# A change to a kernel

A Trainium2 kernel in raw Bass. Each change is traced through the code before it is run; then its result is given, and at the end why.

## The inputs

From the reference program:

~~~python
kernel_name = 'mk_gnn_ffn_d1_gnn_r8_17f448'
~~~

The reference program's inputs, by name, type and shape:

~~~text
x: float32 [6250, 256]
src: int32 [206250]
dst: int32 [206250]
edge_attr_64: float32 [206250, 64]
L0_gnn_Wq: float32 [256, 256]
L0_gnn_bq: float32 [256]
L0_gnn_Wk: float32 [256, 256]
L0_gnn_bk: float32 [256]
L0_gnn_Wv: float32 [256, 256]
L0_gnn_bv: float32 [256]
L0_gnn_We: float32 [256, 64]
L0_gnn_Wskip: float32 [256, 256]
L0_gnn_bskip: float32 [256]
L0_gnn_Wbeta: float32 [1, 768]
L0_gnn_ln1_g: float32 [256]
L0_gnn_ln1_b: float32 [256]
L0_gnn_ln2_g: float32 [256]
L0_gnn_ln2_b: float32 [256]
L0_gnn_W1: float32 [1024, 256]
L0_gnn_b1: float32 [1024]
L0_gnn_W2: float32 [256, 1024]
L0_gnn_b2: float32 [256]
L0_ffn_sW1: float32 [256, 256]
L0_ffn_sb1: float32 [256]
L0_ffn_sW2: float32 [256, 128]
L0_ffn_sb2: float32 [128]
L0_ffn_sW3: float32 [128, 256]
L0_ffn_sb3: float32 [256]
L0_ffn_eW1: float32 [4, 256, 128]
L0_ffn_eb1: float32 [4, 128]
L0_ffn_eW2: float32 [4, 128, 64]
L0_ffn_eb2: float32 [4, 64]
L0_ffn_eW3: float32 [4, 64, 256]
L0_ffn_eb3: float32 [4, 256]
L0_ffn_gW: float32 [256, 4]
L0_ffn_gb: float32 [4]
~~~

## The kernel

This version passes the check below. Parts that the changes do not touch are left out, as marked.

~~~python
from contextlib import ExitStack
import numpy as np
import concourse.bass as bass
from concourse import mybir
F32 = mybir.dt.float32
I32 = mybir.dt.int32
U32 = mybir.dt.uint32
ALU = mybir.AluOpType
ACT = mybir.ActivationFunctionType
AX = mybir.AxisListType
P = 128
BIG = 1.0e30
FLOOR = 1.0e29
LN_EPS = 1e-5
def mean_and_var(dve, ch, stats, mean, var, n):
    ch.step(dve.tensor_tensor(mean[:, :], stats[:, :, 1], stats[:, :, 4], ALU.subtract))
    ch.step(dve.tensor_tensor(var[:, :], mean[:, :], mean[:, :], ALU.mult))
    ch.step(dve.scalar_tensor_tensor(out=var[:, :], in0=var[:, :], scalar=n / 4.0, in1=stats[:, :, 2], op0=ALU.mult, op1=ALU.add))
    ch.step(dve.tensor_tensor(var[:, :], var[:, :], stats[:, :, 5], ALU.add))
    ch.step(dve.tensor_scalar(var[:, :], var[:, :], 1.0 / n, None, ALU.mult))
    ch.step(dve.tensor_tensor(mean[:, :], stats[:, :, 1], stats[:, :, 4], ALU.add))
    ch.step(dve.tensor_scalar(mean[:, :], mean[:, :], 0.5, None, ALU.mult))
def build(nc, a, out):
    N = out.shape[0]
    D = a["x"].shape[1]
# ... lines 26 to 29 left out
    DE = a["edge_attr"].shape[1]
    GN = P // H
    GB = P // GN
    NG = NB * GB
    T = a["tiles"]
    CH = T * P
    E = a["edges"]
# ... lines 37 to 39 left out
    SCALE = 1.0 / float(np.sqrt(C))
    SLOTS = 4
# ... lines 42 to 48 left out
    NO = 2 * NG
    OW = CH // 2
    TO = T // 2
    HP = P // 2
    SW = OW + HP
    KB = SW // P
    HR = P // C
    assert T == 5 and KB * P == SW and DE == HP
    KV = 2 * D
    FP = KV + DE
    ZW = D + DE
    K3 = DE + GN
    BC = -(-(NO + 1) // P)
    SKIP = float(1 << 17)
# ... lines 63 to 66 left out
    src_d = nc.dram_tensor("src_front", [HP + a["src"].shape[0]], I32, kind="Internal").ap()
    bk_d = nc.dram_tensor("bk_row", [D], F32, kind="Internal").ap()
    bound_d = nc.dram_tensor("bounds", [BC * P], I32, kind="Internal").ap()
# ... lines 70 to 74 left out
    top = ExitStack()
    def sem(name):
        return top.enter_context(nc.semaphore(name))
# ... lines 78 to 80 left out
        def step(self, ins):
            self.n += 1
            ins.then_inc(self.sem, 1)
            self.eng.wait_ge(self.sem, self.base + self.n)
    with top:
        def sbt(stack, name, shape, dt=F32):
            return stack.enter_context(nc.sbuf_tensor(name, shape, dt))
        def pst(stack, name, shape, dt=F32):
            return stack.enter_context(nc.psum_tensor(name, shape, dt))
# ... lines 90 to 96 stand in the diff
            seln = sbt(mid, "seln", [P, GN])
            selh = sbt(mid, "selh", [P, H])
            hmask = sbt(mid, "hmask", [P, HR])
# ... lines 100 to 102 left out
            lenb = sbt(mid, "lenb", [P, NO + 2 * GB])
            posb = sbt(mid, "posb", [P, 2 * KB])
            sel_ready = sem("sel_ready")
            with ExitStack() as s1:
# ... lines 107 to 122 left out
                firsts = sbt(s1, "firsts", [P, NCH], I32)
# ... lines 124 to 127 left out
                rowi = sbt(s1, "rowi", [P, BC], I32)
                drow = sbt(s1, "drow", [P, BC, P], I32)
                cnt2 = sbt(s1, "cnt2", [P, BC])
                starti = sbt(s1, "starti", [P, BC], I32)
                srow = sbt(s1, "srow", [1, BC * P], I32)
                brow = sbt(s1, "brow", [P, NO + 1], I32)
                browf = sbt(s1, "browf", [P, NO + 1])
                srowf = sbt(s1, "srowf", [1, BC * P])
                lens = sbt(s1, "lens", [1, NO])
# ... lines 137 to 157 left out
                with nc.Block() as block:
                    @block.sync
                    def _(sp):
# ... lines 161 to 163 left out
                        sp.dma_start(bk_d.rearrange("(d o) -> d o", o=1), a["W3"][:, DE:DE + 1]).then_inc(bk_stored, 16)
# ... lines 165 to 170 left out
                        sp.dma_start(src_d[HP:], a["src"]).then_inc(src_stored, 16)
                        sp.dma_start(src_d[0:HP], a["src"][0:HP]).then_inc(src_stored, 16)
# ... lines 173 to 175 left out
                        for c in range(KD):
                            sp.dma_start(WeP[c * DE:(c + 1) * DE, :, c * C:(c + 1) * C],
# ... lines 178 to 188 left out
                        sp.dma_start(brow[:, :], bound_d[0:NO + 1].partition_broadcast(P)).then_inc(bounds_landed, 16)
# ... lines 190 to 207 left out
                    def _(pool):
                        pool.memset(ident[:, :], 0.0).then_inc(consts_ready, 1)
                        pool.iota(rowi[:, :], pattern=[[ON * P, BC]], base=0, channel_multiplier=ON).then_inc(bval_ready, 1)
                        pool.wait_ge(consts_ready, 1)
                        pool.affine_select(out=ident[:, :], in_=ident[:, :], compare_op=ALU.not_equal, fill=1.0,
# ... lines 213 to 215 left out
                        for c in range(BC):
                            pool.indirect_dma_start(
                                out=drow[:, c, :], out_offset=None, in_=dst_rows,
                                in_offset=bass.IndirectOffsetOnAxis(ap=rowi[:, c:c + 1], axis=0),
# ... lines 220 to 240 left out
                        chp.step(pool.iota(nid[:, 0:NG], pattern=[[GN, NG]], base=-DE, channel_multiplier=1,
# ... lines 242 to 256 left out
                        chp.step(pool.tensor_scalar(posb[:, :], posb[:, :], 0.5, SKIP, ALU.add, ALU.mult))
                        pool.sem_inc(sel_ready, 1)
# ... lines 259 to 264 left out
                    def _(dve):
# ... lines 266 to 270 left out
                        def count_rows(c):
                            ch.step(dve.tensor_scalar(hits[:, :], firsts[:, :], bval[:, c:c + 1], 0.0, ALU.is_lt, ALU.add,
# ... lines 273 to 283 left out
                        ch.step(dve.tensor_scalar(cnt[:, :], cnt[:, :], -1.0, 0.0, ALU.add, ALU.max))
                        ch.step(dve.tensor_copy(rowi[:, :], cnt[:, :]))
                        dve.sem_inc(rowi_ready, 1)
                        dve.wait_ge(tiles_seen, NB)
                        mean_and_var(dve, ch, stats, mean, var, D)
                        dve.sem_inc(stats_done, 1)
# ... lines 290 to 297 left out
                        def rows_out(i):
                            if i >= 2:
                                dve.wait_ge(kv_stored[i % 2], 16 * (i // 2))
                            for j in range(W7):
                                n = i * W7 + j
                                dve.wait_ge(kv_filled, n + 1)
                                dve.tensor_tensor(kvs[i % 2][:, j, :], pkv[n % 3][:, :], bkv[:, :], ALU.add).then_inc(kv_emptied, 1)
# ... lines 305 to 309 left out
                        for c in range(BC):
                            ch.step(dve.tensor_scalar(hits2[:, :], drow[:, c, :], bval[:, c:c + 1], 0.0, ALU.is_lt, ALU.add,
                                                      accum_out=cnt2[:, c:c + 1]))
                        ch.step(dve.scalar_tensor_tensor(out=cnt[:, :], in0=cnt[:, :], scalar=float(P), in1=cnt2[:, :],
                                                         op0=ALU.mult, op1=ALU.add))
                        dve.tensor_copy(starti[:, :], cnt[:, :]).then_inc(start_ready, 1)
                        dve.wait_ge(bias_landed, 32)
                        for i in range(N7):
                            rows_out(i)
                            if i + 2 < N7:
                                normalize(i + 2)
                            if i == 0:
                                dve.wait_ge(bounds_landed, 32)
                                ch.step(dve.tensor_copy(srowf[:, :], srow[:, :]))
                                ch.step(dve.tensor_sub(lens[:, :], srowf[:, 1:NO + 1], srowf[:, 0:NO]))
                                ch.step(dve.tensor_reduce(mlen[:, :], lens[:, :], AX.X, ALU.max))
                                ch.step(dve.tensor_scalar(passes[:, :], mlen[:, :], 1.0, None, ALU.max))
                                ch.step(dve.tensor_scalar(offs[:, 0:NO], srowf[:, 0:NO], float(E), None, ALU.min))
                                ch.step(dve.tensor_copy(browf[:, :], brow[:, :]))
                                ch.step(dve.tensor_sub(lenb[:, 0:NO], browf[:, 1:NO + 1], browf[:, 0:NO]))
                                ch.step(dve.tensor_scalar(lenb[:, 0:NO], lenb[:, 0:NO], SKIP, None, ALU.mult))
                    @block.scalar
                    def _(act):
                        ch = Chain(act, "act1")
                        act.wait_ge(wv_landed, 16)
                        for f in range(KD):
                            act.wait_ge(tp_filled, f + 1)
                            act.activation(Wkv[:, f, 0:D], tp[f % 2][:, 0:D], ACT.Copy).then_inc(tp_emptied, 1)
# ... lines 338 to 342 left out
                        def transposed(i, j):
                            n = WKT + i * W7 + j
                            act.wait_ge(tp_filled, n + 1)
                            act.activation(xT[i % 2][:, :, j * P:(j + 1) * P], tp[n % 2][:, 0:KD * P].rearrange(
                                "p (k n) -> p k n", n=P), ACT.Copy).then_inc(tp_emptied, 1)
                        for j in range(W7):
                            transposed(0, j)
                        for i in range(N7):
                            if i >= 2:
                                act.wait_ge(q_stored[i % 2], 16 * (i // 2 + (i % 2 == 0)))
                            for n, (h0, w) in enumerate(q_steps):
# ... lines 354 to 362 left out
                    def _(pe):
                        pe.wait_ge(consts_ready, 2)
                        pe.wait_ge(wq_landed, 48)
                        for f in range(KD):
                            for o in range(KD):
                                t = pe.transpose(tp[f % 2][:, o * P:(o + 1) * P], Wk[:, o, f * P:(f + 1) * P], ident[:, :])
                            t.then_inc(tp_filled, 1)
                        def transpose_rows(i, j):
# ... lines 371 to 373 left out
                            for c in range(KD):
                                t = pe.transpose(tp[n % 2][:, c * P:(c + 1) * P], xs[i % 2][:, j, c * P:(c + 1) * P], ident[:, :])
# ... lines 376 to 386 left out
                        for i in range(N7):
                            for n, (h0, w) in enumerate(q_steps):
# ... lines 389 to 399 left out
                                if i + 1 < N7:
                                    transpose_rows(i + 1, j)
# ... lines 402 to 408 stand in the diff
                qh = [sbt(s2, f"qh{i}", [P, KD, HP // ON, KD, C]) for i in range(2)]
                Pw = sbt(s2, "Pw", [P, SW])
                PT = sbt(s2, "PT", [P, KB, P])
                Zs = sbt(s2, "Zs", [P, ZW])
                outT = sbt(s2, "outT", [P, KD, 2, HP])
                zeaT = sbt(s2, "zeaT", [P, HR, 2, HP])
                nM = sbt(s2, "nM", [P, NB, GB])
                nMo = sbt(s2, "nMo", [P, GB])
                nMn = sbt(s2, "nMn", [P, GB])
                nmx = sbt(s2, "nmx", [P, GB])
                dM = sbt(s2, "dM", [P, GB])
                corr = sbt(s2, "corr", [P, GB])
                lsum = sbt(s2, "lsum", [P, GB])
                cdiag = sbt(s2, "cdiag", [P, GB, GN])
                ldiag = sbt(s2, "ldiag", [P, GB, GN])
                We = sbt(s2, "We", [P, KD, DE])
                Utmp = sbt(s2, "Utmp", [P, H, CW])
                ring = [pst(s2, f"ring{i}", [P, 4 * P]) for i in range(2)]
                pS = pst(s2, "pS", [P, 4 * P])
                pPT = pst(s2, "pPT", [P, 4 * P])
                pZ = pst(s2, "pZ", [P, 4 * P])
                pZv = pst(s2, "pZv", [P, 4 * P])
                pZe = pst(s2, "pZe", [P, 4 * P])
                pM = pst(s2, "pM", [P, 4 * P])
                HB = GB // 2
                PAIRS = [(t, min(t + 2, T)) for t in range(0, T, 2)]
                RB = len(PAIRS) * GB
                RING0 = 2 * len(PAIRS)
                assert RB % 2 == 0 and GB == 2 * SLOTS and len(PAIRS) == KB
# ... lines 438 to 447 stand in the diff
                neq_done, pass_ready = sem("neq_done"), sem("pass_ready")
                ring_filled, ring_emptied = sem("ring_filled"), sem("ring_emptied")
# ... lines 450 to 456 left out
                def long_loop(eng):
                    longest = eng.value_load(passes[0:1, 0:1], min_val=1, max_val=E)
                    return longest, eng.Fori(0, longest, OW)
                def blocks_done(eng, longest):
                    return eng.snap(((longest + (OW - 1)) // OW) * NB)
                with nc.Block() as block:
# ... lines 463 to 472 stand in the diff
                                cols = slice(o * OW, (o + 1) * OW)
                                sp.dma_start(F3[s][DE:K3, cols].bitcast(I32), a["dst"][bass.ds(at, OW)].partition_broadcast(GN)
                                             ).then_inc(f3_landed[s], 16)
                                sp.dma_start(F3[s][0:DE, cols], a["edge_attrT"][:, bass.ds(at, OW)]).then_inc(f3_landed[s], 16)
                        def load_q(half, first):
                            sp.dma_start(qb[half][:, :, :], q_v[:, :, bass.ds(first, HP)]).then_inc(qb_landed[half], 16)
                        def starts(first, n):
                            _, at = nc.values_load_multi_w_load_instructions(
# ... lines 481 to 494 stand in the diff
                            sp.wait_ge(pass_ready, ps + 1)
                            sp.sem_inc(load_turns, 1)
                            with sp.Fori(0, NB) as b:
# ... lines 498 to 504 stand in the diff
                                    k = 2 * (j % HB)
# ... lines 506 to 515 stand in the diff
                        def gather(j):
                            s = j % SLOTS
                            for t in range(T):
                                col = t if t < KB else t + 1
                                pool.indirect_dma_start(
                                    out=F[s][:, t, 0:KV], out_offset=None, in_=kv_d,
                                    in_offset=bass.IndirectOffsetOnAxis(ap=srcg[j % GB][:, col:col + 1], axis=0),
# ... lines 523 to 525 left out
                        for j in range(2):
                            pool.wait_ge(idx_ready, j + 1)
                            gather(j)
                        longest, loop = long_loop(pool)
                        with loop as e0:
                            ps = e0 // OW
                            with pool.Fori(0, NB) as b:
                                it = pool.snap(ps * NB + b)
                                for j in range(GB):
                                    pool.wait_ge(slot_free, it * GB + (j + 3))
                                    pool.sem_inc(gather_turns, 1)
                                    pool.wait_ge(idx_ready, it * GB + (j + 3))
                                    pool.sem_inc(gather_turns, 1)
                                    gather(j + 2)
# ... lines 540 to 545 stand in the diff
                        dve.memset(pZv[:, :], 0.0).then_inc(blank, 1)
                        for s in range(SLOTS):
                            dve.memset(F[s][:, :, 0:KV], 0.0).then_inc(blank, 1)
                        dve.memset(pZe[0:DE, :], 0.0).then_inc(blank, 1)
                        dve.memset(outT[:, :, :, :], 0.0).then_inc(blank, 1)
                        dve.memset(zeaT[:, :, :, :], 0.0).then_inc(blank, 1)
                        for i in range(2):
                            dve.memset(qh[i][:, :, :, :, :], 0.0).then_inc(blank, 1)
                        ch.step(dve.memset(cdiag[:, :, :], 0.0))
# ... lines 555 to 576 stand in the diff
                            dve.tensor_scalar(F3[j][DE:K3, :], F3[j][DE:K3, :].bitcast(I32), nid[DE:K3, c], None,
                                              ALU.not_equal).then_inc(neq_done, 1)
                        def maximum(j, value):
                            dve.wait_ge(s_done, value)
                            ch.step(dve.tensor_reduce(nmx[:, j:j + 1], pS[:, 0:SW], AX.X, ALU.max, negate=True))
                            dve.tensor_tensor(nMn[:, j:j + 1], nmx[:, j:j + 1], nMo[:, j:j + 1], ALU.min).then_inc(max_done, 1)
                        def pt_out(value):
                            dve.wait_ge(pt_filled, value)
                            dve.tensor_copy(PT[:, :, :], pPT[:, 0:SW].rearrange("p (t r) -> p t r", r=P)).then_inc(pt_emptied, 1)
                        def spread(half, value):
                            dve.wait_ge(qb_landed[half], value)
# ... lines 588 to 592 left out
                        def halves_out(half, value):
                            dve.wait_ge(zt_filled, value)
                            for h in range(HR):
                                rows = slice(h * C, (h + 1) * C)
                                dve.tensor_copy(outT[rows, :, half, :].rearrange("p c (x n) -> p c x n", n=ON),
                                                pZv[rows, :].rearrange("p (x c h n) -> p c x h n", c=KD, h=HR, n=ON)[:, :, :, h, :])
                            for c in range(KD):
                                m = dve.tensor_copy(zeaT[c * DE:(c + 1) * DE, :, half, :].rearrange("p h (x n) -> p x h n", n=ON),
                                                    pZe[0:DE, :].rearrange("p (x c h n) -> p c x h n", c=KD, h=HR, n=ON)[:, c, :, :, :])
                            m.then_inc(copied, 1)
                        def merge(block, value):
                            dve.wait_ge(proj_done, value)
                            Ub = U[:, block, :].rearrange("p a (h c) -> p (a h) c", c=CW)
                            ch.step(dve.tensor_tensor(Utmp[:, :, :], Ub,
                                                      pM[:, H * CW:H * CW + H][:, :, None].to_broadcast([P, H, CW]), ALU.mult))
                            ch.step(dve.tensor_tensor(Ub, Utmp[:, :, :],
                                                      pM[:, 0:H * CW].rearrange("p (h c) -> p h c", c=CW), ALU.add))
                            dve.sem_inc(merged, 1)
# ... lines 611 to 616 left out
                        for j in range(2):
                            neq(j, slice(j, j + 1), F3N)
# ... lines 619 to 623 left out
                        with loop as e0:
                            ps = e0 // OW
                            pbase = ps * (NB * BATCH + 4)
                            with dve.Fori(0, NB) as b:
# ... lines 628 to 632 left out
                                for j in range(GB):
                                    neq((j + 2) % SLOTS, bass.ds(b * GB + (j + 2), 1), it * (2 * F3N) + F3N * ((j + 2) // SLOTS + 1))
                                    if j == GB - 1:
                                        dve.wait_ge(p_done, it * GB + GB)
                                        ch.step(diagonal(ldiag, lsum))
                                        dve.wait_ge(max_done, it * GB + GB)
                                        dve.tensor_sub(dM[:, :], nMn[:, :], nMo[:, :]).then_inc(dM_done, 1)
# ... lines 640 to 648 stand in the diff
                                    if j == 0:
                                        halves_out(1, it * GB + 1)
                                    if j == HB:
                                        halves_out(0, it * GB + (HB + 1))
                                    if j % HB == HB - 1:
                                        spread(j // HB, it * 16 + 32)
                                    pt_out(it * GB + (j + 2))
                                dve.wait_ge(corr_done, it + 1)
                                diagonal(cdiag, corr).then_inc(cdiag_done, 1)
# ... lines 658 to 664 stand in the diff
                        it = blocks_done(dve, longest)
                        ch = Chain(dve, "dve2e")
                        halves_out(1, it * GB + 1)
                        merge(slice(NB - 1, NB), it + 1)
                    @block.scalar
                    def _(act):
                        def ft_out(j, q, n, value):
                            t0, t1 = PAIRS[q]
                            w = (t1 - t0) * P
                            act.wait_ge(ring_filled, value)
                            act.activation(FT[j % 2][:, :, t0 * P:t1 * P], ring[n % 2][:, 0:KD * w].rearrange("p (k e) -> p k e", e=w),
                                           ACT.Copy).then_inc(ring_emptied, 1)
                        def weights(j, value):
                            act.wait_ge(max_done, value)
                            act.activation(Pw[:, :], pS[:, 0:SW], ACT.Exp, bias=nMn[:, j:j + 1],
                                           accum_out=lsum[:, j:j + 1]).then_inc(p_done, 1)
                        def ea_out(s, value):
                            act.wait_ge(ea_filled, value)
                            act.activation(F[s][:, :, KV:FP], pM[:, 0:T * DE].rearrange("p (t d) -> p t d", d=DE), ACT.Copy
                                           ).then_inc(ea_emptied, 1)
                        def g3_out(half, value):
                            act.wait_ge(g3_filled, value)
# ... lines 687 to 692 stand in the diff
                        for j in range(2):
                            for q in range(len(PAIRS)):
# ... lines 695 to 699 left out
                        with loop as e0:
                            ps = e0 // OW
                            with act.Fori(0, NB) as b:
                                it = act.snap(ps * NB + b)
                                rb = act.snap(it * RB + RING0)
                                for j in range(GB):
# ... lines 706 to 710 left out
                                    act.wait_ge(slot_free, it * GB + (SLOTS + j + 1))
                                    act.activation(Zs[:, :], pZ[:, 0:ZW], ACT.Copy).then_inc(z_out, 1)
# ... lines 713 to 718 stand in the diff
                                        act.activation(corr[:, :], dM[:, :], ACT.Exp).then_inc(corr_done, 1)
                    @block.tensor
                    def _(pe):
                        def g3(half):
                            for c in range(KD):
                                m = pe.matmul(pM[0:DE, c * HR * HP:(c + 1) * HR * HP].rearrange("p (x r) -> p x r", r=C), We[:, c, :],
                                              qh[half][:, c, :, c, :], start=True, stop=True)
                            m.then_inc(g3_filled, 1)
                        def ft(j, q, n):
                            t0, t1 = PAIRS[q]
                            w = (t1 - t0) * P
                            for t in range(t0, t1):
                                for k in range(KD):
                                    m = pe.transpose(ring[n % 2][:, k * w + (t - t0) * P:k * w + (t - t0 + 1) * P],
                                                     F[j][:, t, k * P:(k + 1) * P], ident[:, :])
                            m.then_inc(ring_filled, 1)
                        def scores(j, s):
                            half, g = j // HB, (j % HB) * 2
                            for c in range(KD):
                                for o in range(2):
                                    pe.matmul(pS[o * HP:(o + 1) * HP, o * HP:o * HP + OW],
                                              qh[half][:, c, g + o, :, :].rearrange("p c r -> p (c r)"),
                                              FT[j % 2][:, c, o * OW:(o + 1) * OW], start=(c == 0), stop=False)
                            for o in range(2):
                                m = pe.matmul(pS[o * HP:(o + 1) * HP, o * HP:o * HP + OW],
                                              G3[half][0:K3, g + o, :, :].rearrange("p c r -> p (c r)"),
                                              F3[s][0:K3, o * OW:(o + 1) * OW], start=False, stop=True)
                            m.then_inc(s_done, 1)
                        def pt():
                            for t in range(KB):
                                m = pe.transpose(pPT[:, t * P:(t + 1) * P], Pw[:, t * P:(t + 1) * P], ident[:, :])
                            m.then_inc(pt_filled, 1)
                        def z_part(s, t):
                            for o in range(2):
                                rows = slice(o * HP, (o + 1) * HP)
                                m = pe.matmul(pZ[rows, 0:ZW], PT[:, t, rows], F[s][:, o * TO + t, D:FP], start=(t == 0), stop=(t == KB - 1))
                            return m
                        def ea_rows(s):
# ... lines 757 to 762 stand in the diff
                                pe.matmul(pZv[:, g].rearrange("p (o c r) -> p o c r", o=2, c=KD)[:, :, c, :], Zs[:, c * P:(c + 1) * P],
                                          ident[:, :].rearrange("p (o c r) -> p o c r", o=2, c=KD)[:, :, c, :], start=True, stop=True)
                            pe.transpose(pZe[0:DE, g], Zs[:, D:ZW], ident[:, :]).then_inc(zt_filled, 1)
                        def project():
                            byhead = pM[:, 0:H * CW].rearrange("p (h c) -> p h c", c=CW)
                            pairs = pM[:, 0:H * CW].rearrange("p (k h c) -> p k h c", k=KD, c=CW)
                            for c in range(KD):
                                pe.matmul(byhead[:, c * HR:(c + 1) * HR, 0:C], outT[:, c, :, :].rearrange("p a n -> p (a n)"),
                                          ident[:, :].rearrange("p (h c) -> p h c", c=C), start=(c == 0), stop=False)
                            for h in range(HR):
                                pe.matmul(pairs[:, :, h, 0:C], zeaT[:, h, :, :].rearrange("p a n -> p (a n)"), WeP[:, h, :].rearrange("p (k c) -> p k c", k=KD),
                                          start=False, stop=False)
                            pe.matmul(byhead[:, :, C], ldiag[:, :, :].rearrange("p g n -> p (g n)"), selh[:, :], start=False, stop=False)
# ... lines 776 to 781 stand in the diff
                        n = 0
                        for j in range(2):
                            pe.wait_ge(gathered[j], 16 * T)
# ... lines 785 to 798 left out
                        with loop as e0:
                            ps = e0 // OW
                            with pe.Fori(0, NB) as b:
                                it = pe.snap(ps * NB + b)
                                rb = pe.snap(it * RB + RING0)
                                for j in range(GB):
                                    m = j * len(PAIRS)
                                    s, s2 = j % SLOTS, (j + 2) % SLOTS
                                    if j % HB == HB - 1:
                                        pe.wait_ge(g3_emptied, it * 2 + (2 if j < HB else 3))
                                    pe.wait_ge(ring_emptied, rb + m)
                                    pe.wait_ge(neq_done, it * GB + (j + 2))
# ... lines 811 to 816 stand in the diff
                                    if j == 2:
                                        pe.wait_ge(qh_ready[1], it * KD + KD)
# ... lines 819 to 824 left out
                                    for t in range(KB):
                                        z = z_part(s, t)
                                    z.then_inc(slot_free, 1)
                                    pe.wait_ge(gathered[s2], it * (16 * T * 2) + 16 * T * ((j + 2) // SLOTS + 1))
                                    for q in range(len(PAIRS)):
                                        pe.wait_ge(ring_emptied, rb + (m + q - 1))
                                        ft(s2, q, RING0 + m + q)
                                    if j == 1:
                                        pe.wait_ge(merged, it + 1)
                                    if j == 2:
# ... lines 835 to 842 stand in the diff
                                    if j % HB == 0:
                                        pe.wait_ge(copied, it * 2 + (1 if j < HB else 2))
# ... lines 845 to 851 left out
        with ExitStack() as s3:
            W = W7
            xnb = sbt(s3, "xnb", [P, W, D])
            xb = sbt(s3, "xb", [P, W, D])
            ob = sbt(s3, "ob", [P, W, D])
# ... lines 857 to 924 left out
            with nc.Block() as block:
                @block.sync
                def _(sp):
# ... lines 928 to 960 left out
                    if N7 > 1:
                        with sp.Fori(1, N7) as i:
                            sp.wait_ge(xn_used, i)
                            sp.dma_start(xnb[:, :, :], xn_v[:, bass.ds(i * W, W), :]).then_inc(xn_landed, 16)
                            sp.wait_ge(x_used, i)
                            sp.dma_start(xb[:, :, :], x_d[:, bass.ds(i * W, W), :]).then_inc(xb_landed, 16)
                @block.gpsimd
                def _(pool):
# ... lines 969 to 972 left out
                    pool.sem_inc(out_free, 1)
                    if N7 > 1:
                        with pool.Fori(0, N7 - 1) as i:
                            pool.wait_ge(out_ready, i + 1)
                            pool.sem_inc(store_turns, 1)
                            pool.dma_start(out[bass.ds(i * W * P, W * P), :].rearrange("(j p) d -> p j d", p=P), accb[:, :, :]
                                           ).then_inc(out_stored, 16)
                            pool.wait_ge(out_stored, i * 16 + 16)
                            pool.sem_inc(out_free, 1)
# ... lines 982 to 992 left out
                def _(dve):
                    ch = Chain(dve, "dve3")
                    dve.sem_inc(nat_emptied, 1)
# ... lines 996 to 1002 left out
                    with dve.Fori(0, N7) as i:
# ... lines 1004 to 1008 left out
                        def layernorm(dst, src, t0, t1):
# ... lines 1010 to 1013 left out
                            dve.sem_inc(var_ready, 1)
# ... lines 1015 to 1020 left out
                        def after_attention(p, t0, t1):
# ... lines 1022 to 1024 left out
                            dve.tensor_reduce(zb[:, tt], tb[:, tt, :], AX.X, ALU.add).then_inc(z_ready, 1)
# ... lines 1026 to 1034 left out
                            if p == NPT - 1:
                                dve.sem_inc(xn_used, 1)
                            ch.step(layernorm(db, tb, t0, t1))
                            ch.step(dve.tensor_tensor(db[:, tt, :], db[:, tt, :], wide(lnp[:, 0, :], w), ALU.mult))
                            dve.tensor_tensor(yb[:, tt, :], db[:, tt, :], wide(lnp[:, 1, :], w), ALU.add).then_inc(y_ready, 1)
                            dve.wait_ge(y_ready, i * NPT + (p + 1))
                            ch.step(dve.tensor_tensor(db[:, tt, :], yb[:, tt, :], wide(rows[:, D:2 * D], w), ALU.add))
                        def after_ffn(p, t0, t1):
# ... lines 1043 to 1053 left out
                            if p == NPT - 1:
                                dve.sem_inc(x_used, 1)
# ... lines 1056 to 1121 left out
                        dve.sem_inc(out_ready, 1)
                        assert ch.n == DVE3 * NPT + DVE3_STEP, ch.n
                @block.scalar
                def _(act):
                    act.sem_inc(tr_emptied, 1)
                    act.sem_inc(hid_emptied, 1)
                    act.wait_ge(rows_set, 2)
                    with act.Fori(0, N7) as i:
                        hid_i = act.snap(i * HIDN)
                        hn = [0]
                        def transposed(r, p):
                            for j in range(*parts[p]):
                                act.wait_ge(tr_filled, i * (3 * W) + (r * W + j + 1))
                                act.activation(rT[:, :, j * P:(j + 1) * P], tr[j % 2][:, 0:KD * P].rearrange(
                                    "p (k n) -> p k n", n=P), ACT.Copy).then_inc(tr_emptied, 1)
# ... lines 1137 to 1272 left out
def kernel(**inputs):
# ... lines 1274 to 1276 left out
    N, D = g["x"].shape
    E, DE = g["edge_attr_64"].shape
    NP = -(-N // P) * P
    tiles = -(-int(E * 16 * 1.1) // (N * P))
    CH = tiles * P
# ... lines 1282 to 1290 left out
    def T(w):
# ... lines 1292 to 1319 left out
~~~

## The check

Each version is built for the chip and then run in the instruction-level simulator with its race detector on. The run must end, and the outputs must be finite and agree with the reference within bounds. A version can fail by a data race, a semaphore race, a deadlock, NaN or inf, wrong values, a read of memory that it has not written, or a refusal by the build. The simulator fills memory that was never written with NaN and refuses most reads of bytes that still belong to an earlier tile.

## Change 1, to the kernel above

~~~diff
--- before.py
+++ after.py
@@ -90,7 +90,7 @@
         ident = sbt(top, "ident", [P, P])
         U = sbt(top, "U", [P, NB, H * CW])
         passes = sbt(top, "passes", [1, 1], I32)
-        offs = sbt(top, "offs", [1, NO + 2 * GB], I32)
+        offs = sbt(top, "offs", [1, NO + 4 * GB], I32)
         consts_ready = sem("consts_ready")
         mid = ExitStack()
         with mid:
@@ -402,7 +402,9 @@
             with ExitStack() as s2:
                 F = [sbt(s2, f"F{i}", [P, T, FP]) for i in range(SLOTS)]
                 F3 = [sbt(s2, f"F3{i}", [P, CH]) for i in range(SLOTS)]
-                srci = [sbt(s2, f"srci{i}", [P, 2 * KB], I32) for i in range(GB)]
+                srows = sbt(s2, "srows", [2 * GB, KB * P], I32)
+                srowsf = sbt(s2, "srowsf", [2 * GB, KB * P])
+                idxf = sbt(s2, "idxf", [P, KB, 2 * GB])
                 srcg = [sbt(s2, f"srcg{i}", [P, 2 * KB], I32) for i in range(GB)]
                 FT = [sbt(s2, f"FT{i}", [P, KD, CH]) for i in range(2)]
                 qb = [sbt(s2, f"qb{i}", [P, KD, HP]) for i in range(2)]
@@ -438,10 +440,10 @@
                 we_landed = sem("we_landed")
                 qb_landed = [sem(f"qb_landed{i}") for i in range(2)]
                 qh_ready = [sem(f"qh_ready{i}") for i in range(2)]
-                idx_landed = [sem(f"idx_landed{i}") for i in range(GB)]
+                rows_landed, rows_read, turned, idxf_ready = sem("rows_landed"), sem("rows_read"), sem("turned"), sem("idxf_ready")
                 f3_landed = [sem(f"f3_landed{i}") for i in range(SLOTS)]
                 gathered = [sem(f"gathered{i}") for i in range(SLOTS)]
-                IDX, F3N, AHEAD = 32, 64, 6
+                ROWN, F3N, AHEAD, TURN = 32 * GB, 64, 4, 3
                 slot_free, idx_ready = sem("slot_free"), sem("idx_ready")
                 ea_filled, ea_emptied, ea_turns = sem("ea_filled"), sem("ea_emptied"), sem("ea_turns")
                 load_turns, gather_turns = sem("load_turns"), sem("gather_turns")
@@ -463,10 +465,9 @@
                     @block.sync
                     def _(sp):
                         src_t = src_d[HP:]
-                        def load_indices(oa, ob, j):
-                            s, done = srci[j % GB], idx_landed[j % GB]
-                            sp.dma_start(s[:, 0:KB], src_t[bass.ds(oa, KB * P)].rearrange("(t p) -> p t", p=P)).then_inc(done, 16)
-                            sp.dma_start(s[:, KB:2 * KB], src_d[bass.ds(ob, KB * P)].rearrange("(t p) -> p t", p=P)).then_inc(done, 16)
+                        def load_rows(oa, ob, j):
+                            for o, v in enumerate((src_t[bass.ds(oa, KB * P)], src_d[bass.ds(ob, KB * P)])):
+                                sp.dma_start(srows[2 * j + o:2 * j + o + 1, :], v.rearrange("(a n) -> a n", a=1)).then_inc(rows_landed, 16)
                         def load_edges(oa, ob, j):
                             s = j % SLOTS
                             for o, at in enumerate((oa, ob)):
@@ -481,14 +482,21 @@
                                 offs[0:1, bass.ds(first, n)], engines=[mybir.EngineType.SP], min_val=0, max_val=E,
                                 skip_runtime_bounds_check_because="clamped to E by the vector engine")
                             return at
-                        at = starts(0, 2 * AHEAD)
-                        for j in range(AHEAD):
-                            load_indices(at[2 * j], at[2 * j + 1], j)
+                        for h in range(0, GB, HB):
+                            at = starts(2 * h, 2 * HB)
+                            for j in range(HB):
+                                load_rows(at[2 * j], at[2 * j + 1], h + j)
+                        at = starts(0, 4)
                         for i in range(2):
                             load_q(i, i * HP)
                         sp.dma_start(We[:, :, :], a["W3"].rearrange("(k p) f -> p k f", p=P)[:, :, 0:DE]).then_inc(we_landed, 16)
                         for j in range(2):
                             load_edges(at[2 * j], at[2 * j + 1], j)
+                        sp.wait_ge(rows_read, 1)
+                        for h in range(0, GB, HB):
+                            at = starts(2 * GB + 2 * h, 2 * HB)
+                            for j in range(HB):
+                                load_rows(at[2 * j], at[2 * j + 1], h + j)
                         longest, loop = long_loop(sp)
                         with loop as e0:
                             ps = e0 // OW
@@ -498,7 +506,7 @@
                                 it = sp.snap(ps * NB + b)
                                 for j in range(GB):
                                     if j % HB == 0:
-                                        at = starts(b * (2 * GB) + 2 * (j + 2), 2 * (HB + AHEAD - 2))
+                                        at = starts(b * (2 * GB) + 2 * (j + 2), 2 * HB)
                                         sp.wait_ge(qh_ready[j // HB], it * KD + KD)
                                         sp.sem_inc(load_turns, 1)
                                         load_q(j // HB, (b + 1) * P + (j // HB) * HP)
@@ -506,10 +514,16 @@
                                     sp.wait_ge(slot_free, it * GB + (j + 3))
                                     sp.sem_inc(load_turns, 1)
                                     load_edges(at[k], at[k + 1], j + 2)
-                                    k += 2 * (AHEAD - 2)
-                                    load_indices(at[k], at[k + 1], j + AHEAD)
+                                    if TURN <= j < TURN + HB:
+                                        if j == TURN:
+                                            sp.wait_ge(rows_read, it + 2)
+                                            sp.sem_inc(load_turns, 1)
+                                        i = 2 * (j - TURN)
+                                        ra = starts(b * (2 * GB) + (4 * GB + 2 * i), 4)
+                                        for r in range(2):
+                                            load_rows(ra[2 * r], ra[2 * r + 1], i + r)
                             done = sp.snap(ps * NB + NB)
-                            sp.wait_ge(idx_landed[AHEAD - 1], done * IDX + IDX)
+                            sp.wait_ge(rows_landed, done * ROWN + 2 * ROWN)
                             sp.sem_inc(load_turns, 1)
                     @block.gpsimd
                     def _(pool):
@@ -540,6 +554,10 @@
                     @block.vector
                     def _(dve):
                         ch = Chain(dve, "dve2")
+                        def rows_out(value):
+                            dve.wait_ge(rows_landed, value)
+                            dve.tensor_copy(srowsf[:, :], srows[:, :]).then_inc(rows_read, 1)
+                        rows_out(ROWN)
                         dve.sem_inc(slot_free, SLOTS)
                         for o in range(2):
                             dve.memset(pS[o * HP:(o + 1) * HP, (1 - o) * OW:(1 - o) * OW + HP], -BIG).then_inc(blank, 1)
@@ -555,22 +573,22 @@
                         ch.step(dve.memset(ldiag[:, :, :], 0.0))
                         dve.sem_inc(cdiag_done, 1)
                         ch.step(dve.memset(nM[:, :, :], FLOOR))
-                        ch.step(dve.tensor_scalar(offs[:, NO:NO + 2 * GB], offs[:, 0:2 * GB], float(OW), float(E), ALU.add, ALU.min))
+                        ch.step(dve.tensor_scalar(offs[:, NO:NO + 4 * GB], offs[:, 0:4 * GB], float(OW), float(E), ALU.add, ALU.min))
                         ch.step(dve.tensor_scalar(lenb[:, NO:NO + 2 * GB], lenb[:, 0:2 * GB], -OW * SKIP, None, ALU.add))
                         dve.sem_inc(pass_ready, 1)
                         dve.wait_ge(blank, 12)
                         def join_indices(j, first, value):
-                            dve.wait_ge(idx_landed[j], value)
+                            dve.wait_ge(idxf_ready, value)
                             for o in range(2):
                                 w = slice(o * KB, (o + 1) * KB)
-                                dve.scalar_tensor_tensor(out=srcg[j][:, w], in0=posb[:, w], scalar=lenb[:, first(o)], in1=srci[j][:, w],
+                                dve.scalar_tensor_tensor(out=srcg[j][:, w], in0=posb[:, w], scalar=lenb[:, first(o)], in1=idxf[:, :, 2 * j + o],
                                                          op0=ALU.subtract, op1=ALU.max).then_inc(cut, 1)
                             cuts[0] += 2
                             dve.wait_ge(cut, cuts[1] + cuts[0])
                             dve.tensor_copy(srcg[j][HP:P, KB - 1:KB], srcg[j][HP:P, KB:KB + 1]).then_inc(idx_ready, 1)
                         cuts = [0, 0]
-                        for j in range(AHEAD - 1):
-                            join_indices(j, lambda o: slice(2 * j + o, 2 * j + o + 1), IDX)
+                        for j in range(AHEAD):
+                            join_indices(j, lambda o: slice(2 * j + o, 2 * j + o + 1), 1)
                         CUT0 = cuts[0]
                         def neq(j, c, value):
                             dve.wait_ge(f3_landed[j], value)
@@ -640,9 +658,11 @@
                                         ch.step(dve.tensor_copy(nM[:, bass.ds(b, 1), :].rearrange("p a g -> p (a g)"), nMn[:, :]))
                                         dve.wait_ge(dM_done, it + 1)
                                         ch.step(dve.tensor_copy(nMo[:, :], nM[:, bass.ds(nb, 1), :].rearrange("p a g -> p (a g)")))
-                                    n = j + AHEAD - 1
+                                    n = j + AHEAD
                                     cuts[0], cuts[1] = 2 * j + CUT0, cut_i
-                                    join_indices(n % GB, lambda o: bass.ds(b * (2 * GB) + (2 * n + o), 1), it * IDX + IDX * (n // GB + 1))
+                                    join_indices(n % GB, lambda o: bass.ds(b * (2 * GB) + (2 * n + o), 1), it + (1 + n // GB))
+                                    if j == TURN - 1:
+                                        rows_out(it * ROWN + 2 * ROWN)
                                     maximum((j + 1) % GB, it * GB + (j + 2))
                                     if j == 1:
                                         merge(bass.ds(pb, 1), it + 1)
@@ -658,7 +678,7 @@
                                 assert ch.n == BATCH, ch.n
                             ch.base, ch.n = pbase + NB * BATCH + base, 0
                             ch.step(dve.tensor_scalar(offs[:, 0:NO], offs[:, 0:NO], float(OW), float(E), ALU.add, ALU.min))
-                            ch.step(dve.tensor_scalar(offs[:, NO:NO + 2 * GB], offs[:, 0:2 * GB], float(OW), float(E), ALU.add, ALU.min))
+                            ch.step(dve.tensor_scalar(offs[:, NO:NO + 4 * GB], offs[:, 0:4 * GB], float(OW), float(E), ALU.add, ALU.min))
                             ch.step(dve.tensor_scalar(lenb[:, 0:NO], lenb[:, 0:NO], -OW * SKIP, None, ALU.add))
                             ch.step(dve.tensor_scalar(lenb[:, NO:NO + 2 * GB], lenb[:, 0:2 * GB], -OW * SKIP, None, ALU.add))
                             dve.sem_inc(pass_ready, 1)
@@ -687,6 +707,11 @@
                             act.activation(G3[half][0:DE, :, :, :].rearrange("p x c r -> p c x r"),
                                            pM[0:DE, :].rearrange("p (c x r) -> p c x r", c=KD, r=C), ACT.Copy
                                            ).then_inc(g3_emptied, 1)
+                        def idx_out(value):
+                            act.wait_ge(turned, value)
+                            act.activation(idxf[:, :, :].rearrange("p t x -> p (t x)"), pM[:, T * DE:T * DE + KB * 2 * GB], ACT.Copy
+                                           ).then_inc(idxf_ready, 1)
+                        idx_out(1)
                         act.sem_inc(z_out, 1)
                         g3_out(0, 1)
                         n = 0
@@ -713,6 +738,10 @@
                                     for q in range(len(PAIRS)):
                                         m = j * len(PAIRS) + q
                                         ft_out(j, q, RING0 + m, rb + (m + 1))
+                                    if j == TURN:
+                                        act.wait_ge(idx_ready, it * GB + GB)
+                                        act.wait_ge(ea_filled, it * GB + (j + 2))
+                                        idx_out(it + 2)
                                     ea_out((j + 1) % SLOTS, it * GB + (j + 2))
                                     if j == GB - 1:
                                         act.wait_ge(dM_done, it + 1)
@@ -757,6 +786,11 @@
                             for t in range(T):
                                 m = pe.transpose(pM[:, t * DE:(t + 1) * DE], F3[s][0:DE, t * P:(t + 1) * P], ident[0:DE, 0:DE])
                             m.then_inc(ea_filled, 1)
+                        def turn_rows():
+                            for t in range(KB):
+                                m = pe.transpose(pM[:, T * DE + t * 2 * GB:T * DE + (t + 1) * 2 * GB], srowsf[:, t * P:(t + 1) * P],
+                                                 ident[0:2 * GB, 0:2 * GB])
+                            m.then_inc(turned, 1)
                         def zt(j):
                             g = slice((j % HB) * P, (j % HB + 1) * P)
                             for c in range(KD):
@@ -776,6 +810,9 @@
                             pe.matmul(pM[:, H * CW:H * CW + H], cdiag[:, :, :].rearrange("p g n -> p (g n)"), selh[:, :],
                                       start=False, stop=True).then_inc(proj_done, 1)
                         pe.sem_inc(zt_filled, 1)
+                        pe.wait_ge(rows_read, 1)
+                        turn_rows()
+                        pe.wait_ge(idxf_ready, 1)
                         pe.wait_ge(we_landed, 16)
                         pe.wait_ge(qh_ready[0], KD)
                         g3(0)
@@ -811,6 +848,8 @@
                                     pe.wait_ge(p_done, it * GB + (j + 1))
                                     scores((j + 1) % GB, (j + 1) % SLOTS)
                                     pe.wait_ge(ea_emptied, it * GB + (j + 1))
+                                    if j == TURN + 1:
+                                        pe.wait_ge(idxf_ready, it + 2)
                                     if j == 1:
                                         pe.wait_ge(cdiag_done, it + 1)
                                         project()
@@ -835,8 +874,12 @@
                                         pe.wait_ge(g3_emptied, it * 2 + 2)
                                     if j == 5:
                                         pe.wait_ge(g3_emptied, it * 2 + 3)
-                                    if j in (1, 2, 5):
+                                    if j == TURN:
+                                        pe.wait_ge(rows_read, it + 2)
+                                    if j in (1, 2, TURN, 5):
                                         pe.sem_inc(ea_turns, 1)
+                                    if j == TURN:
+                                        turn_rows()
                                     ea_rows((j + 1) % SLOTS)
                                     pe.wait_ge(p_done, it * GB + (j + 2))
                                     pt()
~~~

### Trace

1. The diff, hunk by hunk.
 - `offs` grows to `NO + 4 * GB`.
 - The `srci` tiles go; `srows`, `srowsf` [16, 384] and `idxf` [P, 3, 16] arrive.
 - `idx_landed` goes; `rows_landed`, `rows_read`, `turned`, `idxf_ready` arrive. `ROWN` = 256, `AHEAD` = 4, `TURN` = 3.
 - SP: `load_rows` replaces `load_indices`, two sets in the prologue, one per block at j = 3..6, and a new end-of-pass wait.
 - DVE: `rows_out` in prologue and loop, `join_indices` reads `idxf`, the wrapped part of `offs` is 32 wide.
 - ACT: `idx_out` reads `pM[:, 320:368]`.
 - PE: `turn_rows` writes those columns, with waits around it.

2. Shapes. The asserts give GB = 8, HB = 4, KB = 3, OW = 320, HP = 64, T = 5, DE = 64. `turn_rows` transposes [16, 128] with `ident[0:16, 0:16]` into [128, 16] three times, at columns 320, 336 and 352 of `pM`. The end is 368 of 512, so one bank. Input, identity and output are fp32. `load_rows` fills row 2j+o with 384 consecutive indices, so `idxf[p, t, 2j+o]` is index t*128+p, the value `srci[j][p, o*KB+t]` held. Converting int32 to fp32 is exact for node numbers below 2^24. Shapes and layout agree.

3. Does `rows_landed` have one meaning at each wait? Set 0 is 16 DMAs of 16, hence 256 = `ROWN`, and `rows_out(ROWN)` waits for all of it. SP issues set 1 only after `sp.wait_ge(rows_read, 1)`, which the DVE copy signals on completion. At block it, DVE waits for (it+2)*256, so sets 0..it+1. Set it+2 is issued at SP j = 3 after `rows_read` reaches it+2, which is that very copy. No later DMA can fill the count early, the hazard the Trainium skill's DMA page describes for a semaphore shared by transfers in flight. The SP wait `done * ROWN + 2 * ROWN` equals everything issued. The same edges protect `srows` from being overwritten while DVE reads it.

4. Which rows does each set carry? At j = 3, 4, 5, 6, i = 0, 2, 4, 6, and `starts(b * 16 + (32 + 2 * i), 4)` covers groups i and i+1 of block b+2. With b = 0 this is 32..47. With b = NB-1 the last read ends at 16*NB + 32 = NO + 32, the end of `offs`. b = NB-2 reads NO..NO+15, and b = NB-1 reads NO+16..NO+31: blocks 0 and 1 of the next pass, equal to `offs[0:32] + OW`. The edge offsets use `starts(b * 16 + 2 * (j + 2), 8)`, with k at most 6. In the prologue `starts(2 * GB + 2 * h, 8)` stays below 32, inside NO for at least two blocks.

5. Can DVE rewrite `offs` at the end of a pass while SP still reads it? The last read is at SP j = 6. DVE's `neq` at j = 7 waits on `f3_landed[1]`, raised by SP's `load_edges` at j = 7, issued after those register loads fed the row DMAs. The next pass reads after `pass_ready`. Ordered both ways.

6. `srowsf`: could DVE at j = 2 overwrite it while PE transposes? Just before, join n = 6 waits `idxf_ready` >= it+1. That comes from `idx_out`, which waits `turned` it+1, raised by the previous block's last transpose; for it = 0 the prologue transpose. PE's next read waits `rows_read` it+2. Both directions are covered.

7. `idxf`: joins at j = 0..3 take n = 4..7 from version it+1; joins at j = 4..7 take n = 8..11 and wait it+2. `idx_out(it + 2)` must not begin before join n = 7 ends. `idx_ready` is 4 before the loop and 8*it + 8 after j = 3, exactly `it * GB + GB`. Its increment follows the wait on `cut`, so both reading instructions have completed. `CUT0` becomes 8, and the loop's `2 * j + CUT0` follows; `cut_i` is defined in left-out lines and its per-block step of two cuts per join is unchanged.

8. `pM` is shared with `ea_rows`, `g3` and `project`. At j = 3 PE waits `ea_emptied` 8*it + 4 and, at the top, `g3_emptied` it*2 + 2; the merge of j = 1 is covered by `merged`. So `turn_rows` finds the bank unread. `ea_rows` follows on PE while ACT might read columns 320..367, a PSUM collision by the Trainium skill's PSUM page even with disjoint columns. ACT waits `ea_filled` 8*it + 5 before `idx_out`, so PE has finished both. At j = 4 PE waits `ea_emptied` 8*it + 5, which ACT raises after `idx_out`, plus `idxf_ready` it+2. In the prologue `pe.wait_ge(idxf_ready, 1)` precedes `g3(0)`. No overlap in the bank.

9. Is there a cycle? ACT at j = 3 needs DVE's join n = 7, which comes before `maximum(4)` on DVE. That join needs the edges of tile 5, loaded by SP at j = 3 before SP waits on `rows_read`. `rows_read` it+2 comes from DVE at j = 2, which needs rows loaded in the previous block. PE at j = 3 needs the same copy. DVE at j = 4 needs `idxf_ready` it+2, hence PE j = 3 and ACT j = 3, neither of which waits on DVE's j = 4. Every edge points backwards.

10. Does the shorter lookahead starve the gathers? Pool's `gather(j + 2)` needs `idx_ready` 8*it + j + 3, met by the join at DVE trip j-2; the four prologue joins cover trips 0 and 1. `srcg[n % GB]` is rewritten one trip later relative to its last gather than before. `ea_turns` has a fourth increment per block, and no printed line waits on it.

11. Space and operands. Growth is about 3 KiB per partition net of `srci`. ACT reads PSUM and DVE reads SBUF, both legal; `rows_out` adds no `ch.step`, so `ch.n == BATCH` holds. More registers are loaded in separate `starts` calls, but fewer live at once in the loop.

12. No fault was found. The riskiest access is ACT's read of `pM[:, 320:368]` in mid-block, between the two PE writers and against DVE's reads of `idxf`; `act.wait_ge(ea_filled, ...)`, `act.wait_ge(idx_ready, it * GB + GB)` and PE's `idxf_ready` wait close it. The forecast is a pass, with remaining doubt in the left-out lines and the builder's register use.

Verdict before the run: it passes the check (chance of passing: 83 in 100).

### Result

The version passed the check. It also gave the right result on a Trainium2 chip.

## Why change 1 passed

A near version failed with a data race:

~~~text
PsumBankConflict: PSUM bank conflict (core 0): Activation READ(pM) and the earlier PE WRITE(pM) both use PSUM bank 7, partitions 0-31, and nothing orders them: the earlier instruction is PE instruction #434 and engine Activation is only synchronized with PE instructions through #429.
Prior Instruction I-3368 :  PE Matmult out=[dt.float32@pM_set+256:[[512, 128], [1, 64]]] in=[dt.float32@ident_set:[[128, 64], [1, 64]], dt.float32@F30_set+512:[[640, 64], [1, 128]]] start_tensor_calc=True stop_tensor_calc=True is_transpose=True tile_size=(64, 128) tile_position=(0, 0)  update:S[ea_filled]++1
[cut]
~~~

From that version to this one:

~~~diff
--- before.py
+++ after.py
@@ -741,4 +741,5 @@
                                     if j == TURN:
                                         act.wait_ge(idx_ready, it * GB + GB)
+                                        act.wait_ge(ea_filled, it * GB + (j + 2))
                                         idx_out(it + 2)
                                     ea_out((j + 1) % SLOTS, it * GB + (j + 2))
~~~

The place most easily broken is `pM`, one PSUM bank that now holds the turned indices in columns 320 to 367 beside the edge-attribute transposes in columns 0 to 319. At j == `TURN`, PE issues `turn_rows()` and straight after it `ea_rows(...)`, both writing that bank, while ACT reads it in `idx_out`. The wait inside `idx_out` is on `turned`, which only shows that the first writer has finished; PE goes on to `ea_rows` without waiting for ACT.

The line that keeps it right is `act.wait_ge(ea_filled, it * GB + (j + 2))` before `idx_out(it + 2)`: ACT reads only after the last edge transpose is done. On the other side, PE's `pe.wait_ge(idxf_ready, it + 2)` at j == `TURN + 1` holds its next writes to `pM`.

The near version lacks only that ACT line. Its message names an Activation read of `pM` against a PE transpose from `F30` that updates `ea_filled`, on bank 7, partitions 0-31, with nothing ordering them. The columns are disjoint, so the conflict is by bank. The Trainium skill's PSUM page states the deciding rule: two engines on one bank and quadrant at once collide, whichever bytes they touch, and such accesses must be ordered by bank.

The trace in hindsight. The forecast was right. Step 8 decided it: it asked whether ACT's read could meet `ea_rows` in the same bank and closed that with the `ea_filled` wait, the very line the near version lacks. Step 7 leaned on `cut_i`, and step 10 on "no printed line waits on it" for `ea_turns`; both definitions or uses may sit in left-out lines. The pass settles step 12's doubt over the builder's registers.

To carry over. When a new result is parked in spare columns of a PSUM bank that another producer also fills, check that its reader is ordered against every TensorE write to that bank and quadrant, not just the one it consumes: either the reader waits for the write, or PE waits for the reader before issuing it.
